# A change to a kernel

A Trainium2 kernel in raw Bass. Each change is traced through the code before it is run; then its result is given, and at the end why.

## The inputs

From the reference program:

~~~python
kernel_name = 'mk_early_fusion_embed_d1_tok_img768_r4_630dcc'
~~~

The reference program's inputs, by name, type and shape:

~~~text
x: float32 [16, 3, 128, 128]
x_txt: int32 [16, 128]
L0_tok_ln_weight: float32 [3840]
L0_tok_ln_bias: float32 [3840]
L0_tok_proj_weight: float32 [192, 3840]
L0_tok_proj_bias: float32 [192]
L0_txt_wte: float32 [50257, 192]
L0_txt_W_proj: float32 [512, 192]
L0_txt_ln_w: float32 [192]
L0_txt_ln_b: float32 [192]
L0_txt_W_val: float32 [512, 192]
L0_txt_W_out: float32 [192, 512]
L0_txt_trace0: float32 [8, 64, 64]
L0_attn_qkv_w: float32 [576, 192]
L0_attn_proj_w: float32 [192, 192]
L0_attn_proj_b: float32 [192]
L0_attn_rand_matrix: float32 [12, 16, 32]
L0_ffn_weight_t: int8 [192, 192]
L0_ffn_bias: float32 [192]
~~~

## The kernel

This version passes the check below. Parts that the changes do not touch are left out, as marked.

~~~python
from contextlib import ExitStack
import concourse.bass as bass
from concourse import mybir
ALU = mybir.AluOpType
ACT = mybir.ActivationFunctionType
AX = mybir.AxisListType
F32 = mybir.dt.float32
BF16 = mybir.dt.bfloat16
I32 = mybir.dt.int32
I8 = mybir.dt.int8
B, CH, IMG = 16, 3, 128
PATCH = 16
NW = IMG // PATCH
WIN = PATCH + 2
ROWS = CH * WIN
PIX = ROWS * WIN
PCH = -(-PIX // 128)
PK = PATCH * PATCH * 5 * CH
SEQ = 128
SPB = 8
TT = SEQ // SPB
D = 192
DA, DB = 128, D - 128
NHT, DT = 8, 64
HT = NHT * DT
NH, DH, M = 12, 16, 32
G = 3
HG = NH // G
GD, GM = HG * DH, HG * M
GO = GD + HG
NP = NW * NW
KB = PK // 8
ZB = PATCH // 2 * CH * WIN
TOK = NP + SEQ
PAIRS = B // 2
PT = 2 * TOK
EPS = 1e-5
ATT_EPS = 1e-12
ACT_SCALE = 0.02
EFF_SCALE = 0.02 * 0.01
LR, DECAY = 0.1, 0.99
MAGIC = 1.5 * 2.0 ** 23
def early_fusion_embed(nc, x, x_txt, ln_weight, ln_bias, proj_weight, proj_bias, wte, W_proj, ln_w, ln_b,
                       W_val, W_out, trace0, qkv_w, att_proj_w, att_proj_b, rand_matrix, ffn_w, ffn_b, out):
    with ExitStack() as ctx:
        def sb(name, shape, dt=F32):
            return ctx.enter_context(nc.sbuf_tensor(name, shape, dt))
        def sem(name):
            return ctx.enter_context(nc.semaphore(name))
        bank = [ctx.enter_context(nc.psum_tensor(f"bank{i}", [128, 512], F32)) for i in range(8)]
        ident = sb("ident", [128, 128])
        identb = sb("identb", [128, 128], BF16)
        ones = sb("ones", [128, 128])
        half = sb("half", [128, 16])
# ... lines 55 to 61 left out
        wvoT_a, wvoT_b = sb("wvoT_a", [DA, 2 * D]), sb("wvoT_b", [DB + 1, 2 * D])
        headmask = sb("headmask", [128, GD])
        rnd = sb("rnd", [128, G, M])
        bdq, bdk = sb("bdq", [128, G, GM]), sb("bdk", [128, G, GM])
        ffn8_a, ffn8_b = sb("ffn8_a", [DA, D // 4], I32), sb("ffn8_b", [DB, D // 4], I32)
        ffnw_a, ffnw_b = sb("ffnw_a", [DA, D], BF16), sb("ffnw_b", [DB + 1, D], BF16)
        fbias = sb("fbias", [128, D])
# ... lines 69 to 73 left out
        rows = sb("rows", [128, (TT + 2) * D + TT * (D + 1)])
        tok = rows[:, 0:(TT + 2) * D].rearrange("p (t d) -> p t d", d=D)
        xh = rows[:, (TT + 2) * D:(TT + 2) * D + TT * (D + 1)].rearrange("p (t d) -> p t d", d=D + 1)
        H = rows[:, 0:PAIRS * 3 * D].rearrange("p (t d) -> p t d", d=D)
# ... lines 78 to 94 left out
        mult = sb("mult", [128, PIX])
# ... lines 96 to 122 left out
        xn = cut(128, 3 * D).rearrange("p (t d) -> p t d", t=3)
        xT_a, xT_b = cut(DA, PT), cut(DB + 1, PT)
        Sq = cut(128, G * PT).rearrange("p (g n) -> p g n", g=G)
        Sk = cut(128, G * PT).rearrange("p (g n) -> p g n", g=G)
        qf = cut(128, G * PT).rearrange("p (g n) -> p g n", g=G)
        kf = cut(128, 3 * G * GM).rearrange("p (t n) -> p t n", t=3)
        vt = cut(128, 2 * G * (GD + 1)).rearrange("p (i g n) -> p i g n", i=2, g=G)
        vp = cut(128, 2 * G * (GD + 1)).rearrange("p (g i n) -> p g i n", g=G, i=2)
        kvm = cut(128, 2 * G * GO).rearrange("p (g i n) -> p g i n", g=G, i=2)
        rden = cut(128, 3 * NH).rearrange("p (t g h) -> p t g h", t=3, g=G)
        orow = cut(128, 3 * D).rearrange("p (t d) -> p t d", t=3)
        oT_a, oT_b = cut(DA, PT), cut(DB + 1, PT)
        xn2 = cut(128, 3 * D)
        hb = cut(128, 3 * D).rearrange("p (t d) -> p t d", t=3)
        st1, mv1 = cut(128, 18).rearrange("p (t s) -> p t s", t=3), cut(128, 6).rearrange("p (t s) -> p t s", t=3)
        st2, mv2 = cut(128, 18).rearrange("p (t s) -> p t s", t=3), cut(128, 6).rearrange("p (t s) -> p t s", t=3)
        ve1, rs1, ve2, rs2 = cut(128, 3), cut(128, 3), cut(128, 3), cut(128, 3)
        assert at[0] <= 14400 - NW * D
        q8 = sb("q8", [128, 3 * D + 1], BF16)
        qT_a, qT_b = sb("qT_a", [DA, PT], BF16), sb("qT_b", [DB + 1, PT], BF16)
# ... lines 143 to 159 left out
        ts_ready, tr_ready, xh_ready = sem("ts_ready"), sem("tr_ready"), sem("xh_ready")
        xh_set, xhT_zeroed = sem("xh_set"), sem("xhT_zeroed")
        tt_mm, tt_evac, c_mm, cs_ready = sem("tt_mm"), sem("tt_evac"), sem("c_mm"), sem("cs_ready")
        chain_mm, chain_ready = sem("chain_mm"), sem("chain_ready")
        xc_ready, xsq_ready, pv_ready, pr_ready = sem("xc_ready"), sem("xsq_ready"), sem("pv_ready"), sem("pr_ready")
        px_mm, px_evac, pm_mm, hp_ready, cbc_ready = (
            sem("px_mm"), sem("px_evac"), sem("pm_mm"), sem("hp_ready"), sem("cbc_ready"))
        cbc_mm = sem("cbc_mm")
        passed = sem("passed")
        xc_padded = sem("xc_padded")
        regrouped = [sem(f"regrouped{p}") for p in range(PAIRS)]
        tx_mm, tx_evac = sem("tx_mm"), sem("tx_evac")
        const_ready = sem("const_ready")
        ln1_stats, ln1_mv, ln1_ve, ln1_rstd, xn_ready = (
            sem("ln1_stats"), sem("ln1_mv"), sem("ln1_ve"), sem("ln1_rstd"), sem("xn_ready"))
        ln2_stats, ln2_mv, ln2_ve, ln2_rstd = sem("ln2_stats"), sem("ln2_mv"), sem("ln2_ve"), sem("ln2_rstd")
        xn2_ready, xr_ready, q8_ready, hb_ready = sem("xn2_ready"), sem("xr_ready"), sem("q8_ready"), sem("hb_ready")
        xT_mm, b6_evac, b7_evac = sem("xT_mm"), sem("b6_evac"), sem("b7_evac")
        qk_mm, k_copied, k_squared, q_split = sem("qk_mm"), sem("k_copied"), sem("k_squared"), sem("q_split")
        lg_mm, exp_done = sem("lg_mm"), sem("exp_done")
        v_mm, kv_mm, kvm_ready = sem("v_mm"), sem("kv_mm"), sem("kvm_ready")
        out_mm, rden_ready, o_ready, oT_mm = sem("out_mm"), sem("rden_ready"), sem("o_ready"), sem("oT_mm")
# ... lines 182 to 187 stand in the diff
        junk3 = junk[:].rearrange("p (r s) -> p r s", s=WIN)
        RINGS = [(0.0, 0, 0), (1.0, 1, 0), (1.0, 0, 1), (3.0, 1, 1), (4.0, 2, 1), (4.0, 1, 2), (5.0, 2, 2)]
        SHIFT = [(0, 0), (0, -1), (0, 1), (-1, 0), (1, 0)]
        def window(t4, dy, dx, rows=PATCH):
            return t4[:, :, 1 + dy:1 + dy + rows, 1 + dx:1 + dx + PATCH]
        def rows_of(col, t):
            lo = (SEQ, 0, 2 * SEQ)[t]
            return col[:, lo:lo + 128]
        def batches():
            yield "wqk", [(wqk[:, g, 0:DA], g * 128) for g in range(G)], wqkT_a[:, :]
            yield "wqk", [(wqk[:, g, DA:D], g * 128) for g in range(G)], wqkT_b[0:DB, :]
# ... lines 199 to 210 left out
        EARLY = list(batches())
# ... lines 212 to 215 left out
                  wfT[:, :, DA:D]) for k, lo in ((0, ZB), (1, 0))]
        LATE_BANK = (1, 4, 2, 3)
        TEXT_AT = {3: (0, 1), 7: tuple(range(2, PAIRS - 1))}
        def steps(eng, step):
            step(0, (True, False, False))
# ... lines 221 to 248 stand in the diff
            def load(dst, src, name):
                sp.dma_start(dst, src).then_inc(ld[name], 16)
            def row(t):
                return t.rearrange("(a k) -> a k", a=1)
            def load_pw(k):
                sl = slice(k * PK // 4, (k + 1) * PK // 4)
                sp.dma_start(pw_a[:, sl], proj_weight[0:DA, sl]).then_inc(ldpwa[k], 16)
            load(idx[:, 0:TT], x_txt.rearrange("b (s t) -> (b s) t", t=TT), "idx")
            load(norm[:, 0, :], ln_weight.rearrange("(p k) -> p k", p=128), "norm")
            sp.wait_ge(idx_zeroed, 1)
# ... lines 259 to 281 left out
            sp.wait_ge(xp_zeroed, 4)
# ... lines 283 to 290 left out
            for k in range(2):
                load(rnd[k * GD:(k + 1) * GD, :, :], rand_matrix.rearrange("(g h) d m -> (h d) g m", h=HG), "rand")
            load(ffn8_a[:, :], ffn_w[0:DA, :], "ffnw")
            load(ffn8_b[:, :], ffn_w[DA:D, :], "ffnw")
            load(fbias[:, :], row(ffn_b).broadcast_to([128, D]), "fbias")
            load(wvoT_b[DB:DB + 1, D:2 * D], row(att_proj_b), "aob")
            for b in range(B):
                if b == 0:
                    sp.wait_ge(hp_ready, NW)
                lo = (b % 2) * NP
                sp.dma_start(H[lo:lo + NP, 3 * (b // 2), :],
                             HP[b::B, :, :]).then_inc(regrouped[b // 2], 16)
# ... lines 303 to 320 stand in the diff
            for k in range(2):
                act.dma_start(wqk[k * GD:(k + 1) * GD, :, :],
                              qkv_w[k * D:(k + 1) * D, :].rearrange("(g p) d -> p g d", p=GD)).then_inc(ld["wqk"], 16)
            norm_rows(act, 1)
            for n, (what, src, dst) in enumerate(EARLY):
                act.wait_ge(wt_mm, n + 1)
                parts, cols = dst.shape
                if what == "tr0":
                    nc.scalar.mul(dst, bank[n % 2][0:parts, 0:cols], DECAY).then_inc(wt_evac, 1)
                else:
                    nc.scalar.copy(dst, bank[n % 2][0:parts, 0:cols]).then_inc(wt_evac, 1)
# ... lines 332 to 380 left out
            def step(s, on):
                def key_features(*tiles):
                    for t in tiles:
                        act.wait_ge(lg_mm, 6 * s - 6 + t + 1)
                        nc.scalar.activation(kf[:, t, :], bank[2 + t % 2][:, 0:G * GM], ACT.Exp).then_inc(exp_done, 1)
                def query_features(*groups):
                    for g in groups:
                        act.wait_ge(lg_mm, 6 * s - 6 + 3 + g + 1)
                        nc.scalar.activation(qf[:, g, :], bank[2 + (3 + g) % 2][:, 0:PT],
                                             ACT.Exp).then_inc(exp_done, 1)
# ... lines 391 to 409 left out
                if on[0]:
                    for g in range(G + 1):
                        if g < G:
# ... lines 413 to 415 left out
                            nc.scalar.copy(Sq[0:GD, g, :], z[0:GD, 0:PT]).then_inc(q_split, 1)
                        if g > 0:
                            act.wait_ge(k_copied, 3 * s + g)
                            nc.scalar.activation(Sk[0:GD, g - 1, :], Sk[GD:128, g - 1, :],
                                                 ACT.Square).then_inc(k_squared, 1)
                    act.wait_ge(v_mm, s + 1)
                    for i in range(2):
                        nc.scalar.copy(vp[i * NP:(i + 1) * NP, :, i, 0:GD],
                                       bank[0][i * NP:(i + 1) * NP, 0:D].rearrange("p (g n) -> p g n", g=G))
                    nc.scalar.copy(vt[:, 0, :, 0:GD], bank[0][:, D:2 * D].rearrange("p (g n) -> p g n", g=G))
                    nc.scalar.copy(vt[:, 1, :, 0:GD],
                                   bank[1][:, 0:D].rearrange("p (g n) -> p g n", g=G)).then_inc(rows_freed, 1)
# ... lines 428 to 439 stand in the diff
            def link(ins):
                chain[0] += 1
                ins.then_inc(pool_done, 1)
                pool.wait_ge(pool_done, chain[0])
            nc.gpsimd.memset(idx[:, TT:TT + 2], 0).then_inc(idx_zeroed, 1)
# ... lines 445 to 460 left out
            nc.gpsimd.memset(half[:, :], -0.5).then_inc(half_ready, 1)
# ... lines 462 to 466 left out
            for g in range(TT // 4):
                pool.wait_ge(ts_ready, 4 * g + 4)
                sl = slice(4 * g, 4 * g + 4)
# ... lines 470 to 487 left out
            for w in range(NW):
                pool.wait_ge(pv_ready, w + 1)
                link(nc.gpsimd.tensor_scalar(pve[:, w:w + 1], pvar[:, w:w + 1], EPS, None, ALU.add))
                nc.gpsimd.tensor_tensor(prs[:, w:w + 1], pve[:, w:w + 1], half[:, 0:1], ALU.pow).then_inc(pr_ready, 1)
            pool.wait_ge(ld["fbias"], 16)
            fb3 = fbias[:, :].rearrange("p (a d) -> p a d", a=1).broadcast_to([128, 3, D])
            def step(s, on):
                if on[0]:
                    wait_apart(pool, ln1_mv, s + 1)
                    nc.gpsimd.tensor_scalar(ve1, mv1[:, :, 1], EPS, None, ALU.add).then_inc(ln1_ve, 1)
                    pool.wait_ge(ln1_ve, s + 1)
                    nc.gpsimd.tensor_tensor(rs1, ve1, half[:, 0:3], ALU.pow).then_inc(ln1_rstd, 1)
                if on[2]:
                    wait_apart(pool, ln2_mv, s - 1)
                    nc.gpsimd.tensor_scalar(ve2, mv2[:, :, 1], EPS, None, ALU.add).then_inc(ln2_ve, 1)
                    pool.wait_ge(ln2_ve, s - 1)
# ... lines 504 to 509 stand in the diff
            def link(ins):
                chain[0] += 1
                ins.then_inc(dve_done, 1)
                dve.wait_ge(dve_done, chain[0])
# ... lines 514 to 679 left out
            nc.vector.tensor_tensor(wfT[:, :, DA:D], wfT[:, :, DA:D],
                                    bank[LATE_BANK[3]][:, :].rearrange("p (j d) -> p j d", d=DB),
                                    ALU.add).then_inc(wfT_ready, 1)
# ... lines 683 to 693 left out
                    attention_constants()
            patch_out(NW - 1)
            nc.vector.memset(vt[:, :, :, GD:GD + 1], 1.0)
            link(nc.vector.memset(vp[:, :, :, :], 0.0))
            for i in range(2):
# ... lines 699 to 704 stand in the diff
                        dve.wait_ge(regrouped[s], 32)
                    wait_apart(dve, tx_evac, s + 1)
                    Hs = H[:, bass.ds(3 * s, 3), :]
                    for t in range(3):
                        nc.vector.bn_stats(st1[:, t, :], Hs[:, t, :]).then_inc(ln1_stats, 1)
                    wait_apart(dve, ln1_stats, 3 * s + 3)
                    for t in range(3):
                        ins = nc.vector.bn_aggr(mv1[:, t, :], st1[:, t, :])
                    ins.then_inc(ln1_mv, 1)
                if on[0]:
                    dve.wait_ge(ln1_rstd, s + 1)
                    for t in range(3):
                        ins = nc.vector.tensor_scalar(xn[:, t, :], Hs[:, t, :], mv1[:, t, 0:1], rs1[:, t:t + 1],
                                                      ALU.subtract, ALU.mult)
                    ins.then_inc(xn_ready, 1)
                if on[2]:
# ... lines 721 to 737 stand in the diff
                    wait_apart(dve, rows_freed, freed(s, on, "proj"))
                    for t in range(3):
                        nc.vector.bn_stats(st2[:, t, :], Hp[:, t, :]).then_inc(ln2_stats, 1)
                if on[2]:
                    wait_apart(dve, ln2_stats, 3 * s - 3)
                    for t in range(3):
                        ins = nc.vector.bn_aggr(mv2[:, t, :], st2[:, t, :])
                    ins.then_inc(ln2_mv, 1)
                if on[0]:
                    for g in range(G):
                        dve.wait_ge(qk_mm, 3 * s + g + 1)
                        z = bank[4 + g % 2]
                        nc.vector.tensor_copy(Sk[GD:128, g, :], z[GD:128, 0:PT]).then_inc(k_copied, 1)
                def quantise():
                    dve.wait_ge(ln2_rstd, s - 1)
                    for t in range(3):
                        ins = nc.vector.tensor_scalar(xn2[:, t * D:(t + 1) * D], Hp[:, t, :], mv2[:, t, 0:1],
                                                      rs2[:, t:t + 1], ALU.subtract, ALU.mult)
                    ins.then_inc(xn2_ready, 1)
                    dve.wait_ge(xn2_ready, s - 1)
                    nc.vector.tensor_scalar(xn2, xn2, 1.0 / ACT_SCALE, MAGIC, ALU.mult, ALU.add).then_inc(xr_ready, 1)
                    dve.wait_ge(xr_ready, 2 * s - 3)
# ... lines 760 to 788 stand in the diff
                    for i in range(2):
                        own = slice(i * NP, (i + 1) * NP)
                        ins = nc.vector.reciprocal(rden[own, 0], patches[own, :, i, GD:GO])
                    ins.then_inc(rden_ready, 1)
                    dve.wait_ge(rden_ready, 2 * s - 1)
                    for t in (1, 2):
                        over_sum(orow[:, t, :], 128, rden[:, t], texts[:, t - 1])
                    dve.wait_ge(rden_ready, 2 * s)
                    for i in range(2):
# ... lines 798 to 813 stand in the diff
                                                   scalar=EFF_SCALE, in1=hb[:, 0:2, :], op0=ALU.mult, op1=ALU.add)
                    nc.vector.scalar_tensor_tensor(out=Hp[:, 2, :], in0=bank[1][:, 0:D], scalar=EFF_SCALE,
                                                   in1=hb[:, 2, :], op0=ALU.mult, op1=ALU.add).then_inc(rows_freed, 1)
                if on == (True, True, False):
# ... lines 818 to 823 stand in the diff
                n = src.shape[0]
                return nc.tensor.transpose(dst, src, idt[lo:lo + n, lo:lo + n])
            def spread(n):
                if n >= 3:
                    pe.wait_ge(bc_read, n - 2 if n < 6 else n)
# ... lines 829 to 835 left out
            def early(n):
                what, src, dst = EARLY[n]
# ... lines 838 to 906 left out
            def accumulate(dst, pairs):
                for n, (a, b) in enumerate(pairs):
                    ins = nc.tensor.matmul(dst, a, b, start=(n == 0), stop=(n == len(pairs) - 1))
                return ins
# ... lines 911 to 915 left out
            def chain_b():
# ... lines 917 to 919 left out
                for j in range(4):
                    sl = slice(j * 128, (j + 1) * 128)
# ... lines 922 to 972 left out
            pe.wait_ge(hp_ready, NW)
            pe.wait_ge(px_evac, 2 * NW)
            def turn_rows(what, dst_sem):
                for k, (lo, hi) in enumerate(((0, DA), (DA, D))):
# ... lines 977 to 982 stand in the diff
                def key_logits(*tiles):
# ... lines 984 to 997 stand in the diff
                    key_logits(0, 1)
                if on[2]:
                    pe.wait_ge(o_ready, s - 1)
                    pe.wait_ge(kvm_ready, s - 1)
                    pe.wait_ge(b7_evac, freed(s, on, "proj") - 1)
                    turn_rows(orow, oT_mm)
                if on[1]:
                    key_logits(2)
                    query_logits(0)
                if on[2]:
                    pe.wait_ge(b6_evac, freed6(s, on, "proj"))
# ... lines 1009 to 1018 stand in the diff
                        pe.wait_ge(b6_evac, freed6(s, on, "v") - 1)
                        pe.wait_ge(b7_evac, freed(s, on, "v") - 1)
                    turn_rows(xn, xT_mm)
                    if first:
                        text_rows(PAIRS - 1)
                if on[1]:
                    query_logits(1, 2)
                if on[0]:
                    pe.wait_ge(b6_evac, freed6(s, on, "v"))
                    pe.wait_ge(b7_evac, freed(s, on, "v"))
                    for g in range(G):
                        if g == 2:
                            pe.wait_ge(k_copied, 3 * s + 1)
                            pe.wait_ge(q_split, 3 * s + 1)
                        sl = slice(g * 128, (g + 1) * 128)
                        accumulate(bank[4 + g % 2][:, 0:PT],
                                   [(wqkT_a[:, sl], xT_a), (wqkT_b[:, sl], xT_b)]).then_inc(qk_mm, 1)
                if on[1]:
# ... lines 1037 to 1050 stand in the diff
                    else:
                        pe.wait_ge(rows_freed, freed(s, on, "v") - 1)
                    for t in range(3):
# ... lines 1054 to 1107 stand in the diff
_OUT = ((B, TOK, D), "float32")
def kernel(**inputs):
    import numpy as _np
    import concourse.bacc as _bacc
    from concourse import mybir as _mybir
# ... lines 1113 to 1126 left out
~~~

## The check

Each version is built for the chip and then run in the instruction-level simulator with its race detector on. The run must end, and the outputs must be finite and agree with the reference within bounds. A version can fail by a data race, a semaphore race, a deadlock, NaN or inf, wrong values, a read of memory that it has not written, or a refusal by the build. The simulator fills memory that was never written with NaN and refuses most reads of bytes that still belong to an earlier tile. The race detector takes semaphore waits and drains, with what follows from them, as order. Queue order serves between TensorE's matmuls and transposes, except in the row-tile case below; on another engine it does not order a compute instruction's write after an earlier compute instruction's read, whatever the distance. It also counts as data races, when nothing orders them, two engines on one PSUM bank and 32-partition quadrant, reads included; two matmuls from different row tiles of one tiling mode into one bank and quadrant; and two Pool instructions in which different Q7 cores both read or both write the same 16 partitions, the cores being counted from each operand's start partition. A wait on an engine's compute instruction covers its earlier compute instructions. Most reads of SBUF or PSUM bytes last written under another tensor's name are refused, padding included.

## Change 1, to the kernel above

~~~diff
--- before.py
+++ after.py
@@ -182,6 +182,9 @@
         proj_mm, rows_freed, ct_mm, ffn_mm, stored = (
             sem("proj_mm"), sem("rows_freed"), sem("ct_mm"), sem("ffn_mm"), sem("stored"))
         tile_summed, tile_final = sem("tile_summed"), sem("tile_final")
+        qT_ready, tail_xn2, tail_xr, tail_q8, tail_hb = (
+            sem("qT_ready"), sem("tail_xn2"), sem("tail_xr"), sem("tail_q8"), sem("tail_hb"))
+        tail_qa, tail_qb = sem("tail_qa"), sem("tail_qb")
         xp4 = xp[:].rearrange("p (r c) s -> p c r s", c=CH)
         mult4 = mult[:].rearrange("p (r c s) -> p c r s", c=CH, r=WIN)
         mult3 = mult[:].rearrange("p (r s) -> p r s", s=WIN)
@@ -221,28 +224,27 @@
             step(1, (True, True, False))
             with eng.Fori(2, PAIRS, 1) as s:
                 step(s, (True, True, True))
-            step(PAIRS, (False, True, True))
-            step(PAIRS + 1, (False, False, True))
+        LAST, AHEAD = PAIRS - 1, PAIRS - 2
+        tail_bank = [bank[0], bank[1], bank[2]]
+        tail_rows = [bank[4][:, 0:D], bank[4][:, D:2 * D], bank[5][:, 0:D]]
         def wait_apart(eng, semaphore, count):
             eng.wait_ge(semaphore, count)
             eng.sem_inc(passed, 1)
         def freed(s, on, what):
             if not on[2]:
                 return s + 1
-            before = 3 * s - 4 if on[1] else 3 * s - 5
-            order = ["proj", "v", "ffn"] if on[0] else ["proj", "ffn"]
-            return before + order.index(what) + 1
+            return 3 * s - 4 + ["proj", "v", "ffn"].index(what) + 1
         def freed6(s, on, what):
             if not on[2]:
                 return s + 1
-            return (2 * s - 2 if on[1] else 2 * s - 3) + ("proj", "v").index(what) + 1
+            return 2 * s - 2 + ("proj", "v").index(what) + 1
         def rows_bank(n):
             return 2 + 2 * (n % 3) if n < 6 else 6
         def norm_rows(eng, q):
             eng.wait_ge(norm3_ready, q + 1)
             eng.dma_start(nrow[q:6:3, :], norm3[:, q, :, :].rearrange("p v k -> p (v k)")).then_inc(ld["nrow"], 16)
-        def tile_rows(on, t):
-            return bank[t // 2][:, (t % 2) * D:(t % 2 + 1) * D] if on[1] else bank[t][:, 0:D]
+        def tile_rows(t):
+            return bank[t // 2][:, (t % 2) * D:(t % 2 + 1) * D]
         block = ctx.enter_context(nc.Block())
         @block.sync
         def _(sp):
@@ -303,18 +305,21 @@
             def step(s, on):
                 if on[2]:
                     p = s - 2
-                    if on[1]:
-                        sp.wait_ge(rows_freed, freed(s, on, "ffn"))
-                    else:
-                        sp.wait_ge(tile_final, 1)
+                    sp.wait_ge(rows_freed, freed(s, on, "ffn"))
                     sp.dma_start(out[bass.ds(2 * p, 2), 0:NP, :],
                                  H[:, bass.ds(3 * p, 1), :].rearrange("p t d -> p (t d)")).then_inc(stored, 16)
-                    if not on[1]:
-                        sp.wait_ge(tile_final, 3)
                     sp.dma_start(out[bass.ds(2 * p, 2), NP:TOK, :].rearrange("b n d -> n b d"),
                                  H[:, bass.ds(3 * p + 1, 2), :]).then_inc(stored, 16)
             steps(sp, step)
-            sp.wait_ge(stored, 32 * PAIRS)
+            sp.wait_ge(tile_final, 2)
+            sp.dma_start(out[2 * AHEAD:2 * AHEAD + 2, 0:NP, :], H[:, 3 * AHEAD, :]).then_inc(stored, 16)
+            sp.dma_start(out[2 * AHEAD:2 * AHEAD + 2, NP:TOK, :].rearrange("b n d -> n b d"),
+                         H[:, 3 * AHEAD + 1:3 * AHEAD + 3, :]).then_inc(stored, 16)
+            sp.wait_ge(tile_final, 3)
+            sp.dma_start(out[2 * LAST:2 * LAST + 2, 0:NP, :], H[:, 3 * LAST, :]).then_inc(stored, 16)
+            sp.wait_ge(tile_final, 5)
+            sp.dma_start(out[2 * LAST + 1, NP:TOK, :], H[:, 3 * LAST + 2, :]).then_inc(stored, 16)
+            sp.wait_ge(stored, 32 * PAIRS + 16)
         @block.scalar
         def _(act):
             act.dma_start(norm[:, 1, :], ln_bias.rearrange("(p k) -> p k", p=128)).then_inc(ld["norm"], 16)
@@ -428,12 +433,37 @@
                 if on[2]:
                     act.wait_ge(ct_mm, s - 2 + 1)
                     b7 = bank[7][:, :].bitcast(BF16)
-                    if on[1]:
-                        nc.scalar.copy(qT_a[:, :], b7[:, 0:PT])
-                        nc.scalar.copy(qT_b[0:DB, :], b7[0:DB, PT:2 * PT]).then_inc(b7_evac, 1)
-                    else:
-                        nc.scalar.copy(qT_a[:, :], b7[:, 0:PT]).then_inc(b7_evac, 1)
+                    nc.scalar.copy(qT_a[:, :], b7[:, 0:PT])
+                    nc.scalar.copy(qT_b[0:DB, :], b7[0:DB, PT:2 * PT]).then_inc(b7_evac, 1)
             steps(act, step)
+            def attended(p):
+                act.wait_ge(oT_mm, 2 * p + 1)
+                nc.scalar.copy(oT_a, bank[6][:, 0:PT]).then_inc(b6_evac, 1)
+                act.wait_ge(oT_mm, 2 * p + 2)
+                nc.scalar.copy(oT_b[0:DB, :], bank[7][0:DB, 0:PT]).then_inc(b7_evac, 1)
+            def key_features(t):
+                act.wait_ge(lg_mm, 6 * LAST + t + 1)
+                nc.scalar.activation(kf[:, t, :], bank[2 + t % 2][:, 0:G * GM], ACT.Exp).then_inc(exp_done, 1)
+            def query_features(g):
+                act.wait_ge(lg_mm, 6 * LAST + 3 + g + 1)
+                nc.scalar.activation(qf[:, g, :], bank[2 + (3 + g) % 2][:, 0:PT], ACT.Exp).then_inc(exp_done, 1)
+            key_features(0)
+            key_features(1)
+            attended(AHEAD)
+            key_features(2)
+            for g in range(G):
+                query_features(g)
+            attended(LAST)
+            act.wait_ge(ct_mm, AHEAD + 1)
+            b3 = bank[3][:, :].bitcast(BF16)
+            nc.scalar.copy(qT_a[:, :], b3[:, 0:PT])
+            nc.scalar.copy(qT_b[0:DB, :], b3[0:DB, PT:2 * PT]).then_inc(qT_ready, 1)
+            for t in range(3):
+                act.wait_ge(ct_mm, LAST + 1 + t)
+                nc.scalar.copy(qT_a[:, t * 128:(t + 1) * 128],
+                               bank[7][:, :].bitcast(BF16)[:, t * 128:(t + 1) * 128]).then_inc(tail_qa, 1)
+            act.wait_ge(tile_final, 4)
+            act.dma_start(out[2 * LAST, NP:TOK, :], H[:, 3 * LAST + 1, :]).then_inc(stored, 16)
         @block.gpsimd
         def _(pool):
             chain = [0]
@@ -504,6 +534,18 @@
                     nc.gpsimd.tensor_tensor(rs2, ve2, half[:, 0:3], ALU.pow).then_inc(ln2_rstd, 1)
                     nc.gpsimd.tensor_tensor(hb, H[:, bass.ds(3 * (s - 2), 3), :], fb3, ALU.add).then_inc(hb_ready, 1)
             steps(pool, step)
+            def scale_rows(p):
+                pool.wait_ge(ln2_mv, p + 1)
+                nc.gpsimd.tensor_scalar(ve2, mv2[:, :, 1], EPS, None, ALU.add).then_inc(ln2_ve, 1)
+                pool.wait_ge(ln2_ve, p + 1)
+                nc.gpsimd.tensor_tensor(rs2, ve2, half[:, 0:3], ALU.pow).then_inc(ln2_rstd, 1)
+            scale_rows(AHEAD)
+            pool.wait_ge(xn2_ready, AHEAD + 1)
+            nc.gpsimd.tensor_tensor(hb, H[:, 3 * AHEAD:3 * AHEAD + 3, :], fb3, ALU.add).then_inc(hb_ready, 1)
+            for t in range(3):
+                pool.wait_ge(tile_summed, t + 1)
+                nc.gpsimd.tensor_tensor(xn[:, t, :], H[:, 3 * LAST + t, :], fbias[:, :], ALU.add).then_inc(tail_hb, 1)
+            scale_rows(LAST)
         @block.vector
         def _(dve):
             chain = [0]
@@ -699,6 +741,22 @@
                 nc.vector.memset(vp[i * NP:(i + 1) * NP, :, i, GD:GD + 1], 1.0)
             nc.vector.memset(xT_b[DB:DB + 1, :], 1.0)
             nc.vector.memset(oT_b[DB:DB + 1, :], 1.0).then_inc(const_ready, 1)
+            def mask_products(s):
+                dve.wait_ge(kv_mm, s)
+                kv = bank[6][:, 0:2 * G * (GD + 1)].rearrange("p (a n) -> p a n", a=2 * G)
+                km = kvm.rearrange("p g i n -> p (g i) n")
+                nc.vector.tensor_tensor(km[:, :, 0:GD], kv[:, :, 0:GD],
+                                        headmask[:, :].unsqueeze(1).broadcast_to([128, 2 * G, GD]), ALU.mult)
+                nc.vector.tensor_tensor(km[:, :, GD:GO], kv[:, :, GD:GD + 1].broadcast_to([128, 2 * G, HG]),
+                                        headmask[:, ::DH].unsqueeze(1).broadcast_to([128, 2 * G, HG]),
+                                        ALU.mult).then_inc(kvm_ready, 1)
+            def over_sum(dst, parts, sums, rows):
+                return nc.vector.scalar_tensor_tensor(
+                    out=dst.rearrange("p (g h d) -> p g h d", g=G, h=HG),
+                    in0=sums.unsqueeze(3).broadcast_to([parts, G, HG, DH]), scalar=1.0 / (ATT_EPS * M),
+                    in1=rows[:, :, 0:GD].rearrange("p g (h d) -> p g h d", h=HG), op0=ALU.min, op1=ALU.mult)
+            texts = bank[5][:, 0:2 * G * GO].rearrange("p (t g n) -> p t g n", t=2, g=G)
+            patches = bank[4][:, 0:2 * G * GO].rearrange("p (g i n) -> p g i n", g=G, i=2)
             def step(s, on):
                 if on[0]:
                     if not on[2]:
@@ -721,17 +779,7 @@
                     p = s - 2
                     Hp = H[:, bass.ds(3 * p, 3), :]
                     rows01 = bank[0][:, 0:2 * D].rearrange("p (t d) -> p t d", t=2)
-                if on[2] and not on[1]:
-                    for t in range(3):
-                        dve.wait_ge(proj_mm, s - 1 + t)
-                        ins = nc.vector.tensor_tensor(Hp[:, t, :], bank[t][:, 0:D], Hp[:, t, :], ALU.add)
-                        ins.then_inc(tile_summed, 1)
-                        if t > 0:
-                            dve.wait_ge(tile_summed, t)
-                            nc.vector.bn_stats(st2[:, t - 1, :], Hp[:, t - 1, :]).then_inc(ln2_stats, 1)
-                    dve.wait_ge(tile_summed, 3)
-                    nc.vector.bn_stats(st2[:, 2, :], Hp[:, 2, :]).then_inc(ln2_stats, 1)
-                elif on[2]:
+                if on[2]:
                     dve.wait_ge(proj_mm, s - 1)
                     nc.vector.tensor_tensor(Hp[:, 0:2, :], rows01, Hp[:, 0:2, :], ALU.add)
                     nc.vector.tensor_tensor(Hp[:, 2, :], bank[1][:, 0:D], Hp[:, 2, :], ALU.add).then_inc(rows_freed, 1)
@@ -760,29 +808,10 @@
                     nc.vector.tensor_scalar(xn2, xn2, MAGIC + 127.0, MAGIC - 128.0, ALU.min, ALU.max).then_inc(xr_ready, 1)
                     dve.wait_ge(xr_ready, 2 * s - 2)
                     nc.vector.tensor_scalar(q8[:, 0:3 * D], xn2, MAGIC, None, ALU.subtract).then_inc(q8_ready, 1)
-                def mask_products():
-                    dve.wait_ge(kv_mm, s)
-                    kv = bank[6][:, 0:2 * G * (GD + 1)].rearrange("p (a n) -> p a n", a=2 * G)
-                    km = kvm.rearrange("p g i n -> p (g i) n")
-                    nc.vector.tensor_tensor(km[:, :, 0:GD], kv[:, :, 0:GD],
-                                            headmask[:, :].unsqueeze(1).broadcast_to([128, 2 * G, GD]), ALU.mult)
-                    nc.vector.tensor_tensor(km[:, :, GD:GO], kv[:, :, GD:GD + 1].broadcast_to([128, 2 * G, HG]),
-                                            headmask[:, ::DH].unsqueeze(1).broadcast_to([128, 2 * G, HG]),
-                                            ALU.mult).then_inc(kvm_ready, 1)
-                if on[2] and on[0]:
+                if on[2]:
                     quantise()
                 if on[1]:
-                    mask_products()
-                if on[2] and not on[0]:
-                    quantise()
-                if on[1]:
-                    def over_sum(dst, parts, sums, rows):
-                        return nc.vector.scalar_tensor_tensor(
-                            out=dst.rearrange("p (g h d) -> p g h d", g=G, h=HG),
-                            in0=sums.unsqueeze(3).broadcast_to([parts, G, HG, DH]), scalar=1.0 / (ATT_EPS * M),
-                            in1=rows[:, :, 0:GD].rearrange("p g (h d) -> p g h d", h=HG), op0=ALU.min, op1=ALU.mult)
-                    texts = bank[5][:, 0:2 * G * GO].rearrange("p (t g n) -> p t g n", t=2, g=G)
-                    patches = bank[4][:, 0:2 * G * GO].rearrange("p (g i n) -> p g i n", g=G, i=2)
+                    mask_products(s)
                     dve.wait_ge(out_mm, 2 * s - 1)
                     nc.vector.reciprocal(rden[:, 1:3], texts[:, :, :, GD:GO]).then_inc(rden_ready, 1)
                     dve.wait_ge(out_mm, 2 * s)
@@ -798,16 +827,7 @@
                         own = slice(i * NP, (i + 1) * NP)
                         ins = over_sum(orow[own, 0, :], NP, rden[own, 0], patches[own, :, i])
                     ins.then_inc(o_ready, 1)
-                if on[2] and not on[1]:
-                    dve.wait_ge(ct_mm, s - 1)
-                    nc.vector.tensor_copy(qT_b[0:DB, :], bank[6][0:DB, :].bitcast(BF16)[:, 0:PT]).then_inc(b7_evac, 1)
-                    dve.wait_ge(hb_ready, s - 1)
-                    for t in range(3):
-                        dve.wait_ge(ffn_mm, s - 1 + t)
-                        nc.vector.scalar_tensor_tensor(
-                            out=Hp[:, t, :], in0=bank[t][:, 0:D], scalar=EFF_SCALE,
-                            in1=hb[:, t, :], op0=ALU.mult, op1=ALU.add).then_inc(tile_final, 1)
-                elif on[2]:
+                if on[2]:
                     dve.wait_ge(ffn_mm, s - 1)
                     dve.wait_ge(hb_ready, s - 1)
                     nc.vector.scalar_tensor_tensor(out=Hp[:, 0:2, :], in0=rows01,
@@ -818,6 +838,90 @@
                     for p in range(2, PAIRS):
                         dve.wait_ge(regrouped[p], 32)
             steps(dve, step)
+            HA, HL = H[:, 3 * AHEAD:3 * AHEAD + 3, :], H[:, 3 * LAST:3 * LAST + 3, :]
+            dve.wait_ge(proj_mm, AHEAD + 1)
+            nc.vector.tensor_tensor(HA[:, 0:2, :], bank[0][:, 0:2 * D].rearrange("p (t d) -> p t d", t=2),
+                                    HA[:, 0:2, :], ALU.add)
+            nc.vector.tensor_tensor(HA[:, 2, :], bank[1][:, 0:D], HA[:, 2, :], ALU.add).then_inc(rows_freed, 1)
+            dve.wait_ge(rows_freed, 3 * AHEAD + 3)
+            for t in range(3):
+                nc.vector.bn_stats(st2[:, t, :], HA[:, t, :]).then_inc(ln2_stats, 1)
+            dve.wait_ge(ln2_stats, 3 * AHEAD + 3)
+            for t in range(3):
+                ins = nc.vector.bn_aggr(mv2[:, t, :], st2[:, t, :])
+            ins.then_inc(ln2_mv, 1)
+            mask_products(PAIRS)
+            dve.wait_ge(ln2_rstd, AHEAD + 1)
+            for t in range(3):
+                ins = nc.vector.tensor_scalar(xn2[:, t * D:(t + 1) * D], HA[:, t, :], mv2[:, t, 0:1],
+                                              rs2[:, t:t + 1], ALU.subtract, ALU.mult)
+            ins.then_inc(xn2_ready, 1)
+            dve.wait_ge(out_mm, 2 * PAIRS - 1)
+            nc.vector.reciprocal(rden[:, 1:3], texts[:, :, :, GD:GO]).then_inc(rden_ready, 1)
+            dve.wait_ge(rden_ready, 2 * PAIRS - 1)
+            for t in (1, 2):
+                over_sum(orow[:, t, :], 128, rden[:, t], texts[:, t - 1])
+            dve.wait_ge(out_mm, 2 * PAIRS)
+            for i in range(2):
+                own = slice(i * NP, (i + 1) * NP)
+                ins = nc.vector.reciprocal(rden[own, 0], patches[own, :, i, GD:GO])
+            ins.then_inc(rden_ready, 1)
+            dve.wait_ge(rden_ready, 2 * PAIRS)
+            for i in range(2):
+                own = slice(i * NP, (i + 1) * NP)
+                ins = over_sum(orow[own, 0, :], NP, rden[own, 0], patches[own, :, i])
+            ins.then_inc(o_ready, 1)
+            dve.wait_ge(xn2_ready, AHEAD + 1)
+            nc.vector.tensor_scalar(xn2, xn2, 1.0 / ACT_SCALE, MAGIC, ALU.mult, ALU.add).then_inc(xr_ready, 1)
+            dve.wait_ge(xr_ready, 2 * AHEAD + 1)
+            nc.vector.tensor_scalar(xn2, xn2, MAGIC + 127.0, MAGIC - 128.0, ALU.min, ALU.max).then_inc(xr_ready, 1)
+            dve.wait_ge(xr_ready, 2 * AHEAD + 2)
+            nc.vector.tensor_scalar(q8[:, 0:3 * D], xn2, MAGIC, None, ALU.subtract).then_inc(q8_ready, 1)
+            for t in range(3):
+                dve.wait_ge(proj_mm, LAST + 1 + t)
+                nc.vector.tensor_tensor(HL[:, t, :], tail_bank[t][:, 0:D], HL[:, t, :], ALU.add).then_inc(tile_summed, 1)
+                if t > 0:
+                    dve.wait_ge(tile_summed, t)
+                    nc.vector.bn_stats(st2[:, t - 1, :], HL[:, t - 1, :]).then_inc(ln2_stats, 1)
+            dve.wait_ge(tile_summed, 3)
+            nc.vector.bn_stats(st2[:, 2, :], HL[:, 2, :]).then_inc(ln2_stats, 1)
+            dve.wait_ge(ln2_stats, 3 * LAST + 3)
+            for t in range(3):
+                ins = nc.vector.bn_aggr(mv2[:, t, :], st2[:, t, :])
+            ins.then_inc(ln2_mv, 1)
+            dve.wait_ge(ffn_mm, AHEAD + 1)
+            dve.wait_ge(hb_ready, AHEAD + 1)
+            nc.vector.scalar_tensor_tensor(out=HA[:, 0:2, :], in0=bank[4][:, 0:2 * D].rearrange("p (t d) -> p t d", t=2),
+                                           scalar=EFF_SCALE, in1=hb[:, 0:2, :], op0=ALU.mult,
+                                           op1=ALU.add).then_inc(tile_final, 1)
+            nc.vector.scalar_tensor_tensor(out=HA[:, 2, :], in0=bank[5][:, 0:D], scalar=EFF_SCALE, in1=hb[:, 2, :],
+                                           op0=ALU.mult, op1=ALU.add).then_inc(tile_final, 1)
+            dve.wait_ge(ln2_rstd, LAST + 1)
+            dve.wait_ge(q8_ready, AHEAD + 1)
+            for t in range(3):
+                sl = slice(t * D, (t + 1) * D)
+                nc.vector.tensor_scalar(xn2[:, sl], HL[:, t, :], mv2[:, t, 0:1], rs2[:, t:t + 1],
+                                        ALU.subtract, ALU.mult).then_inc(tail_xn2, 1)
+                dve.wait_ge(tail_xn2, t + 1)
+                nc.vector.tensor_scalar(xn2[:, sl], xn2[:, sl], 1.0 / ACT_SCALE, MAGIC,
+                                        ALU.mult, ALU.add).then_inc(tail_xr, 1)
+                dve.wait_ge(tail_xr, 2 * t + 1)
+                nc.vector.tensor_scalar(xn2[:, sl], xn2[:, sl], MAGIC + 127.0, MAGIC - 128.0,
+                                        ALU.min, ALU.max).then_inc(tail_xr, 1)
+                dve.wait_ge(tail_xr, 2 * t + 2)
+                if t == 0:
+                    dve.wait_ge(ct_mm, AHEAD + 1)
+                nc.vector.tensor_scalar(q8[:, sl], xn2[:, sl], MAGIC, None, ALU.subtract).then_inc(tail_q8, 1)
+            for t in range(3):
+                dve.wait_ge(ct_mm, LAST + 1 + t)
+                nc.vector.tensor_copy(qT_b[0:DB, t * 128:(t + 1) * 128],
+                                      bank[6][0:DB, :].bitcast(BF16)[:, t * 128:(t + 1) * 128]).then_inc(tail_qb, 1)
+            for t in range(3):
+                dve.wait_ge(tail_hb, t + 1)
+                dve.wait_ge(ffn_mm, LAST + 1 + t)
+                nc.vector.scalar_tensor_tensor(
+                    out=HL[:, t, :], in0=tail_bank[t][:, 0:D], scalar=EFF_SCALE,
+                    in1=xn[:, t, :], op0=ALU.mult, op1=ALU.add).then_inc(tile_final, 1)
         @block.tensor
         def _(pe):
             def turn(dst, src, lo=0, idt=ident):
@@ -977,6 +1081,40 @@
                     for t in range(3):
                         ins = turn(rows_of(bank[6 + k][0:hi - lo, :], t), what[:, t, lo:hi])
                     ins.then_inc(dst_sem, 1)
+            def key_tile(t):
+                for g in range(G):
+                    ins = accumulate(bank[2 + t % 2][:, g * GM:(g + 1) * GM], [(rows_of(Sk[:, g, :], t), bdk[:, g, :])])
+                ins.then_inc(lg_mm, 1)
+            def query_group(g):
+                accumulate(bank[2 + (3 + g) % 2][:, 0:PT], [(bdq[:, g, :], Sq[:, g, :])]).then_inc(lg_mm, 1)
+            def weigh_values():
+                for g in range(G):
+                    f, c = slice(g * GM, (g + 1) * GM), 2 * g * (GD + 1)
+                    nc.tensor.matmul(bank[6][:, c:c + 2 * (GD + 1)], kf[:, 0, f],
+                                     vp[:, g].rearrange("p i n -> p (i n)"), start=True, stop=False)
+                    for i in range(2):
+                        ins = nc.tensor.matmul(bank[6][:, c + i * (GD + 1):c + (i + 1) * (GD + 1)],
+                                               kf[:, 1 + i, f], vt[:, i, g, :], start=False, stop=(i == 1))
+                ins.then_inc(kv_mm, 1)
+            def attend_texts():
+                for t in (1, 2):
+                    for g in range(G):
+                        ins = accumulate(bank[5][:, ((t - 1) * G + g) * GO:((t - 1) * G + g + 1) * GO],
+                                         [(rows_of(qf[:, g, :], t), kvm[:, g, t - 1, :])])
+                ins.then_inc(out_mm, 1)
+            def attend_patches():
+                for g in range(G):
+                    ins = accumulate(bank[4][:, 2 * g * GO:2 * (g + 1) * GO],
+                                     [(rows_of(qf[:, g, :], 0), kvm[:, g].rearrange("p i n -> p (i n)"))])
+                ins.then_inc(out_mm, 1)
+            def proj_tile(t, to):
+                return accumulate(to, [(rows_of(oT_a, t), wvoT_a[:, D:2 * D]), (rows_of(oT_b, t), wvoT_b[:, D:2 * D])])
+            def quantised_tile(t, dims_a, dims_b):
+                turn(dims_a[:, t * 128:(t + 1) * 128], q8[:, t * D:t * D + DA], idt=identb)
+                return turn(dims_b[0:DB + 1, t * 128:(t + 1) * 128], q8[:, t * D + DA:(t + 1) * D + 1], idt=identb)
+            def ffn_tile(t, to):
+                sl = slice(t * 128, (t + 1) * 128)
+                return accumulate(to, [(qT_a[:, sl], ffnw_a[:, :]), (qT_b[:, sl], ffnw_b[:, :])])
             def step(s, on):
                 first = on == (True, False, False)
                 second = on == (True, True, False)
@@ -984,14 +1122,11 @@
                     for t in tiles:
                         if not (second and t < 2):
                             pe.wait_ge(exp_done, 6 * s - 6 + t - 1)
-                        for g in range(G):
-                            ins = accumulate(bank[2 + t % 2][:, g * GM:(g + 1) * GM],
-                                             [(rows_of(Sk[:, g, :], t), bdk[:, g, :])])
-                        ins.then_inc(lg_mm, 1)
+                        key_tile(t)
                 def query_logits(*groups):
                     for g in groups:
                         pe.wait_ge(exp_done, 6 * s - 6 + 3 + g - 1)
-                        accumulate(bank[2 + (3 + g) % 2][:, 0:PT], [(bdq[:, g, :], Sq[:, g, :])]).then_inc(lg_mm, 1)
+                        query_group(g)
                 if on[1]:
                     pe.wait_ge(k_squared, 3 * s)
                     pe.wait_ge(q_split, 3 * s)
@@ -1009,10 +1144,8 @@
                     pe.wait_ge(b7_evac, freed(s, on, "proj"))
                     pe.wait_ge(rows_freed, freed(s, on, "proj") - 1)
                     for t in range(3):
-                        ins = accumulate(tile_rows(on, t),
-                                         [(rows_of(oT_a, t), wvoT_a[:, D:2 * D]), (rows_of(oT_b, t), wvoT_b[:, D:2 * D])])
-                        if t == 2 or not on[1]:
-                            ins.then_inc(proj_mm, 1)
+                        ins = proj_tile(t, tile_rows(t))
+                    ins.then_inc(proj_mm, 1)
                 if on[0]:
                     pe.wait_ge(xn_ready, s + 1)
                     if not first:
@@ -1037,14 +1170,7 @@
                     if second:
                         pe.wait_ge(rows_freed, 1)
                     pe.wait_ge(exp_done, 6 * s - 6 + 3)
-                    for g in range(G):
-                        f, c = slice(g * GM, (g + 1) * GM), 2 * g * (GD + 1)
-                        nc.tensor.matmul(bank[6][:, c:c + 2 * (GD + 1)], kf[:, 0, f],
-                                         vp[:, g].rearrange("p i n -> p (i n)"), start=True, stop=False)
-                        for i in range(2):
-                            ins = nc.tensor.matmul(bank[6][:, c + i * (GD + 1):c + (i + 1) * (GD + 1)],
-                                                   kf[:, 1 + i, f], vt[:, i, g, :], start=False, stop=(i == 1))
-                    ins.then_inc(kv_mm, 1)
+                    weigh_values()
                 if on[0]:
                     if first:
                         pe.wait_ge(tx_evac, PAIRS)
@@ -1054,54 +1180,83 @@
                         ins = accumulate(bank[t // 2][:, (t % 2) * D:(t % 2 + 1) * D],
                                          [(rows_of(xT_a, t), wvoT_a[:, 0:D]), (rows_of(xT_b, t), wvoT_b[:, 0:D])])
                     ins.then_inc(v_mm, 1)
-                def quantised_rows():
+                if on[2]:
                     pe.wait_ge(q8_ready, s - 1)
                     pe.wait_ge(b7_evac, freed(s, on, "ffn") - 1)
-                    if not on[1]:
-                        pe.wait_ge(b6_evac, freed6(s, on, "proj"))
                     b7 = bank[7][:, :].bitcast(BF16)
-                    dims_b = b7[0:DB + 1, PT:2 * PT] if on[1] else bank[6][0:DB + 1, :].bitcast(BF16)[:, 0:PT]
                     for t in range(3):
-                        turn(b7[:, t * 128:(t + 1) * 128], q8[:, t * D:t * D + DA], idt=identb)
-                        ins = turn(dims_b[:, t * 128:(t + 1) * 128], q8[:, t * D + DA:(t + 1) * D + 1], idt=identb)
+                        ins = quantised_tile(t, b7, b7[:, PT:2 * PT])
                     ins.then_inc(ct_mm, 1)
-                def attend():
+                if on[1]:
                     pe.wait_ge(kvm_ready, s)
                     pe.wait_ge(exp_done, 6 * s)
                     if on[0]:
                         pe.wait_ge(k_copied, 3 * s + 2)
                         pe.wait_ge(q_split, 3 * s + 2)
-                    for t in (1, 2):
-                        for g in range(G):
-                            ins = accumulate(bank[5][:, ((t - 1) * G + g) * GO:((t - 1) * G + g + 1) * GO],
-                                             [(rows_of(qf[:, g, :], t), kvm[:, g, t - 1, :])])
-                    ins.then_inc(out_mm, 1)
+                    attend_texts()
                     if on[0]:
                         pe.wait_ge(k_copied, 3 * s + 3)
                         pe.wait_ge(q_split, 3 * s + 3)
-                    for g in range(G):
-                        ins = accumulate(bank[4][:, 2 * g * GO:2 * (g + 1) * GO],
-                                         [(rows_of(qf[:, g, :], 0), kvm[:, g].rearrange("p i n -> p (i n)"))])
-                    ins.then_inc(out_mm, 1)
-                if on[2] and on[0]:
-                    quantised_rows()
-                if on[1]:
-                    attend()
-                if on[2] and not on[0]:
-                    quantised_rows()
+                    attend_patches()
                 if on[2]:
-                    pe.wait_ge(b7_evac, freed(s, on, "ffn") + (not on[1]))
-                    if on[1]:
-                        pe.wait_ge(rows_freed, freed(s, on, "ffn") - 1)
-                    else:
-                        pe.wait_ge(tile_summed, 3)
+                    pe.wait_ge(b7_evac, freed(s, on, "ffn"))
+                    pe.wait_ge(rows_freed, freed(s, on, "ffn") - 1)
                     for t in range(3):
-                        sl = slice(t * 128, (t + 1) * 128)
-                        ins = accumulate(tile_rows(on, t),
-                                         [(qT_a[:, sl], ffnw_a[:, :]), (qT_b[:, sl], ffnw_b[:, :])])
-                        if t == 2 or not on[1]:
-                            ins.then_inc(ffn_mm, 1)
+                        ins = ffn_tile(t, tile_rows(t))
+                    ins.then_inc(ffn_mm, 1)
             steps(pe, step)
+            pe.wait_ge(k_squared, 3 * PAIRS)
+            pe.wait_ge(q_split, 3 * PAIRS)
+            for t in range(2):
+                pe.wait_ge(exp_done, 6 * LAST + t - 1)
+                key_tile(t)
+            pe.wait_ge(o_ready, AHEAD + 1)
+            pe.wait_ge(kvm_ready, AHEAD + 1)
+            pe.wait_ge(b7_evac, PAIRS + 2 * AHEAD)
+            turn_rows(orow, oT_mm)
+            pe.wait_ge(exp_done, 6 * LAST + 1)
+            key_tile(2)
+            pe.wait_ge(exp_done, 6 * LAST + 2)
+            query_group(0)
+            pe.wait_ge(b6_evac, PAIRS + AHEAD + 1)
+            pe.wait_ge(b7_evac, PAIRS + 2 * AHEAD + 1)
+            pe.wait_ge(rows_freed, PAIRS + 2 * AHEAD)
+            for t in range(3):
+                ins = proj_tile(t, tile_rows(t))
+            ins.then_inc(proj_mm, 1)
+            for g in (1, 2):
+                pe.wait_ge(exp_done, 6 * LAST + 3 + g - 1)
+                query_group(g)
+            pe.wait_ge(exp_done, 6 * LAST + 3)
+            weigh_values()
+            pe.wait_ge(kvm_ready, PAIRS)
+            pe.wait_ge(exp_done, 6 * PAIRS)
+            attend_texts()
+            attend_patches()
+            pe.wait_ge(o_ready, PAIRS)
+            turn_rows(orow, oT_mm)
+            pe.wait_ge(q8_ready, AHEAD + 1)
+            b3 = bank[3][:, :].bitcast(BF16)
+            for t in range(3):
+                ins = quantised_tile(t, b3, b3[:, PT:2 * PT])
+            ins.then_inc(ct_mm, 1)
+            pe.wait_ge(b6_evac, PAIRS + LAST + 1)
+            pe.wait_ge(b7_evac, PAIRS + 2 * AHEAD + 2)
+            pe.wait_ge(rows_freed, PAIRS + 2 * AHEAD + 1)
+            for t in range(3):
+                proj_tile(t, tail_bank[t][:, 0:D]).then_inc(proj_mm, 1)
+            pe.wait_ge(qT_ready, 1)
+            for t in range(3):
+                ins = ffn_tile(t, tail_rows[t])
+            ins.then_inc(ffn_mm, 1)
+            for t in range(3):
+                pe.wait_ge(tail_q8, t + 1)
+                quantised_tile(t, bank[7][:, :].bitcast(BF16), bank[6][:, :].bitcast(BF16)).then_inc(ct_mm, 1)
+            pe.wait_ge(tile_summed, 3)
+            for t in range(3):
+                pe.wait_ge(tail_qa, t + 1)
+                pe.wait_ge(tail_qb, t + 1)
+                ffn_tile(t, tail_bank[t][:, 0:D]).then_inc(ffn_mm, 1)
 _INS = ["x", "x_txt", "L0_tok_ln_weight", "L0_tok_ln_bias", "L0_tok_proj_weight", "L0_tok_proj_bias", "L0_txt_wte",
         "L0_txt_W_proj", "L0_txt_ln_w", "L0_txt_ln_b", "L0_txt_W_val", "L0_txt_W_out", "L0_txt_trace0",
         "L0_attn_qkv_w", "L0_attn_proj_w", "L0_attn_proj_b", "L0_attn_rand_matrix", "L0_ffn_weight_t", "L0_ffn_bias"]
~~~

### Trace

1. Hunks in order.
 - New semaphores: qT_ready, tail_xn2, tail_xr, tail_q8, tail_hb, tail_qa, tail_qb.
 - steps() loses steps 8 and 9. LAST=7, AHEAD=6, tail_bank = banks 0, 1, 2, tail_rows in banks 4 and 5. freed and freed6 are simplified.
 - SP: stores of pairs 6 and 7 follow tile_final; the final wait is 32*PAIRS+16.
 - ACT: tail exps, attended copies (banks 6, 7), qT copies from bank 3, then bank 7 per tile, and one store.
 - Pool: scale_rows, hb, and xn reused as H plus bias.
 - DVE: helpers hoisted; straight-line tail with q8 per tile and qT_b from bank 6 per tile.
 - PE: helpers hoisted; straight-line tail.

2. Counts when the loop ends (PAIRS=8, last s=7). rows_freed: 8 from v, 6 proj, 6 ffn, so 20. `freed(7)` gives 18, 19, 20 for proj, v, ffn, consistent. b7_evac ends at 20, b6_evac at 14, exp_done and lg_mm at 42, oT_mm at 12, o_ready and kvm_ready at 7, out_mm 14, ct_mm, ffn_mm and q8_ready 6.

3. Could PE hang in its opening? `pe.wait_ge(exp_done, 6 * LAST + t - 1)` asks 41 and 42, already met. `b7_evac, PAIRS + 2 * AHEAD` is 20, met. turn_rows raises oT_mm to 13 and 14; ACT's attended(6) waits for 13 and 14 after two exps, giving b6_evac 15 and b7_evac 21. Key tile 2 waits 43, query 0 waits 44, proj waits 15, 21 and rows_freed 20. Queries 1 and 2 wait 45 and 46; ACT's order key 2, q0, q1, q2 supplies them. No cycle here.

4. Middle of the tail. weigh_values writes bank 6 after b6_evac 15, so ACT has read it. mask_products(8) waits kv_mm 8 and raises kvm_ready to 8; attend_texts waits that and exp_done 48. DVE waits out_mm 15 and 16, with rden_ready 15 and 16, then o_ready 8. PE holds at `pe.wait_ge(o_ready, PAIRS)`, so banks 4 and 5 are free before tail_rows uses them. Is the rewrite of rden ordered after DVE's own s=7 reads? out_mm 15 follows PE's wait on o_ready 7, which those reads precede, so yes.

5. AHEAD's quantising. q8_ready reaches 7 and PE transposes into bank 3; its last reader was the exp counted at 48, already waited for. 768 bf16 columns are 1536 bytes, inside a bank. ACT reads bank 3 after ct_mm 7, and PE next writes banks 0, 1, 2, then 4, 5: disjoint. proj LAST waits b6_evac 16, b7_evac 22 and rows_freed 21, all reached.

6. Pool. hb is written after xn2_ready 7, behind DVE's s=7 ffn reads. xn is rewritten after tile_summed, which follows proj_mm 8 and therefore the PE transposes of xn. scale_rows(LAST) rewrites ve2 after ln2_mv 8; DVE had waited for ln2_rstd 7 by then, so the earlier pow is covered.

7. Stores: tile_final takes 2 from AHEAD and 3 from LAST; the waits 2, 3, 4 and 5 fit. stored totals 192+32+48 = 272 = 32*8+16. This matches.

8. The per-tile quantising of LAST: may DVE write q8 tile 1 while PE reads tile 0? PE:
`pe.wait_ge(tail_q8, t + 1)` then `quantised_tile(t, bank[7]..., bank[6]...)`.
The second turn reads `q8[:, t * D + DA:(t + 1) * D + 1]`. For t=0 that is columns 128 to 192 inclusive, 65 columns. Column 192 is the first of tile 1. DVE writes `q8[:, sl]` with sl = 192:384 at t=1, after waiting only for tail_xn2 2 and tail_xr 3 and 4, all its own. The wait on ct_mm is under `if t == 0` and asks for 7, the AHEAD transposes. So PE's read, released by tail_q8 1, and DVE's write of column 192 have no order between them. The same holds at column 384 for t=1 against t=2. For t=2 the extra column is 576, outside every per-tile write. The value only reaches row DB of the transpose, which `qT_b[0:DB, ...]` does not copy, so numbers survive; the access is unordered all the same.

9. Banks 6 and 7 in the same loop: is a reader kept off while later tiles are written? PE's tile 0 raises ct_mm to 8. ACT then runs `act.wait_ge(ct_mm, LAST + 1 + t)` and copies columns 0:128 from bank 7. PE's next tile waits only tail_q8 2 before writing bank 7, columns 128:256. No wait on tail_qa or tail_qb stands between; those come after the loop, before ffn_tile. The Trainium skill's PSUM page says a TensorE write and a ScalarE or VectorE read of one bank and quadrant collide even at disjoint columns, and software must order them by bank and quadrant. Here ACT's copy of tile 0 and PE's transpose of tile 1 share bank 7, quadrants 0 to 3, unordered.

10. Bank 6 likewise: DVE's copies come after its tile 2 q8, so PE's tile 0 and tile 1 transposes may be finished, but the copy of tile 0 waits ct_mm 8 alone. PE's tile 2 transpose into bank 6 waits tail_q8 3, which precedes that copy. Copy 0 and transpose 2 are unordered, another same-bank pair.

11. The remaining ffn loop waits tail_qa and tail_qb t+1 and tile_summed 3, so banks 0 to 2 are free of the sums. bn_stats reads H, not PSUM. Operands are legal: Pool touches SBUF only, and DVE's scalar_tensor_tensor takes one PSUM input.

12. Weighing: waits are satisfiable and counts agree, so no hang is expected and values would be right on a favourable schedule. Three unordered pairs stand on every schedule in the sense of the detector: q8 columns 192 and 384 (PE read, DVE write), bank 7 (PE write, ACT read) and bank 6 (PE write, DVE read). The forecast is a data race in the LAST tile loop, most likely reported at q8 or bank 7.

Verdict before the run: it fails with a data race (chance of passing: 3 in 100).

### Result

The version failed with a data race.

~~~text
RaceCondition: Single-core race (core 0)
WRITE(q8) without proper synchronization with prior op READ(q8) which is PE instruction #906, but this WRITE is only synchronized with PE instructions through #904.
Prior Instruction I-2181 :  PE Matmult out=[dt.bfloat16@bank6_set:[[1024, 65], [1, 128]]] in=[dt.bfloat16@identb_set:[[128, 128], [1, 128]], dt.bfloat16@q8_set+128:[[577, 128], [1, 65]]] start_tensor_calc=True stop_tensor_calc=True is_transpose=True tile_size=(128, 128) tile_position=(0, 0)  update:S[ct_mm]++1
Current Instruction I-1349 : DVE TensorScalarPtr wait:S[tail_xr]>=4 out=[dt.bfloat16@q8_set+192:[[577, 128], [1, 192]]] in=[dt.float32@arena_set+8712:[[14400, 128], [1, 192]], 12582912] op0=AluOpType.subtract reverse0=False op1=AluOpType.bypass reverse1=False apply_transpose=False is_tensor_scalar_addr=False is_scalar_tensor_tensor=False is_tensor_tensor_scan=False negate_second_output=False  update:S[tail_q8]++1
~~~

## Trying a fix

Step 8: PE #906 reads q8+128, 65 columns, through 192; DVE I-1349, after tail_xr 4, overwrites q8+192 unordered. Steps 9 and 10 add banks 7 and 6. A repair needs ct_mm per tile, and separate banks, since waiting on tail_qb there would deadlock.

~~~diff
--- before.py
+++ after.py
@@ -228,4 +228,6 @@
         tail_bank = [bank[0], bank[1], bank[2]]
         tail_rows = [bank[4][:, 0:D], bank[4][:, D:2 * D], bank[5][:, 0:D]]
+        turned_a = [bank[7], bank[3], bank[5]]
+        turned_b = [bank[6], bank[4], bank[2]]
         def wait_apart(eng, semaphore, count):
             eng.wait_ge(semaphore, count)
@@ -462,5 +464,5 @@
                 act.wait_ge(ct_mm, LAST + 1 + t)
                 nc.scalar.copy(qT_a[:, t * 128:(t + 1) * 128],
-                               bank[7][:, :].bitcast(BF16)[:, t * 128:(t + 1) * 128]).then_inc(tail_qa, 1)
+                               turned_a[t][:, :].bitcast(BF16)[:, t * 128:(t + 1) * 128]).then_inc(tail_qa, 1)
             act.wait_ge(tile_final, 4)
             act.dma_start(out[2 * LAST, NP:TOK, :], H[:, 3 * LAST + 1, :]).then_inc(stored, 16)
@@ -910,11 +912,10 @@
                                         ALU.min, ALU.max).then_inc(tail_xr, 1)
                 dve.wait_ge(tail_xr, 2 * t + 2)
-                if t == 0:
-                    dve.wait_ge(ct_mm, AHEAD + 1)
+                dve.wait_ge(ct_mm, AHEAD + 1 + t)
                 nc.vector.tensor_scalar(q8[:, sl], xn2[:, sl], MAGIC, None, ALU.subtract).then_inc(tail_q8, 1)
             for t in range(3):
                 dve.wait_ge(ct_mm, LAST + 1 + t)
                 nc.vector.tensor_copy(qT_b[0:DB, t * 128:(t + 1) * 128],
-                                      bank[6][0:DB, :].bitcast(BF16)[:, t * 128:(t + 1) * 128]).then_inc(tail_qb, 1)
+                                      turned_b[t][0:DB, :].bitcast(BF16)[:, t * 128:(t + 1) * 128]).then_inc(tail_qb, 1)
             for t in range(3):
                 dve.wait_ge(tail_hb, t + 1)
@@ -1252,5 +1253,5 @@
             for t in range(3):
                 pe.wait_ge(tail_q8, t + 1)
-                quantised_tile(t, bank[7][:, :].bitcast(BF16), bank[6][:, :].bitcast(BF16)).then_inc(ct_mm, 1)
+                quantised_tile(t, turned_a[t][:, :].bitcast(BF16), turned_b[t][:, :].bitcast(BF16)).then_inc(ct_mm, 1)
             pe.wait_ge(tile_summed, 3)
             for t in range(3):
~~~

DVE's tile writes now wait for ct_mm 7, 8 and 9, covering PE's extra-column reads; PE reaches 7 after q8_ready 7, before this loop, and 8 and 9 in the loop after tail_q8 1 and 2, so no cycle arises. Six banks keep the copies apart from later transposes. Bank 3 is free by qT_ready, banks 4, 5 and 2 by tail_q8, and ffn tile 2 reuses bank 2 only after tail_qb 3. A second fault elsewhere in the long tail is the main remaining risk. Chance of passing: 88 in 100.

The patched version passed the check.

The run confirms that the q8 race is gone and that no bank pair is reported; it was not run on a chip. The patch cures the fault. The bank hunks were not tested alone. "A repair needs ct_mm per tile" is too strong: ending the second turn's read at `(t + 1) * D`, with its output one row shorter, would also remove the shared column. Separate banks are not the only cure either: for bank 7 PE could wait for `tail_qa` before the next tile's turns, and for bank 6 it could wait for `tail_qb` if DVE's copy of each tile were moved ahead of its wait for the next tile. The wait gives up the overlap of a tile's q8 write with the previous tile's transposes.

## Why change 1 failed

The check decides it: semaphore waits and drains, with what follows from them, make order, and DVE's waits on its own counts say nothing of PE's read. The 65-column read also stands in the kernel before the change. There one instruction wrote `q8[:, 0:3 * D]`, all three tiles, before `q8_ready`, and DVE's `ffn_mm` wait came before the next rewrite.

On a chip this pair harms nothing by the code, since column 192 lands in row DB, which `qT_b[0:DB, ...]` never copies. The same loop's PSUM bank sharing would harm a chip, by the PSUM page (not run).

The trace in hindsight. The forecast was right. Step 8 decided it, and the message prints the pair that it gave.

The run stopped at q8, so steps 9 and 10, on banks 7 and 6, are confirmed by no message. The patched version has neither sharing: the first turns go to banks 7, 3 and 5, the second to banks 6, 4 and 2, so no later tile is written into a bank still being copied out. Step 12 left open whether q8 or bank 7 would be reported; q8 was.

To carry over. When a whole-buffer handover is split into per-tile handovers, recompute each reader's exact column span and check that no pad or extra column belongs to the next tile's write, or order that write after the read; then check whether a later tile is written into a PSUM bank whose reader on another engine is not ordered with that write.
